# A change to a kernel

A Trainium2 kernel in raw Bass. Each change is traced through the code before it is run; then its result is given, and at the end why.

## The inputs

The reference program's inputs, by name, type and shape:

~~~text
x: float32 [16, 224, 512]
ctx_768: float32 [16, 750, 384]
L0_xattn_Wq: float32 [512, 512]
L0_xattn_bq: float32 [512]
L0_xattn_Wk: float32 [512, 384]
L0_xattn_bk: float32 [512]
L0_xattn_Wv: float32 [512, 384]
L0_xattn_bv: float32 [512]
L0_xattn_Wo: float32 [512, 512]
L0_xattn_bo: float32 [512]
L0_ffn_w1: float32 [8, 512, 256]
L0_ffn_b1: float32 [8, 256]
L0_ffn_w2: float32 [8, 256, 512]
L0_ffn_b2: float32 [8, 512]
L0_ffn_centroids: float32 [8, 512]
L0_ffn_w_route: float32 [8, 512]
~~~

## The kernel

This version passes the check below. Parts that the changes do not touch are left out, as marked.

~~~python
from contextlib import ExitStack
import concourse.bass as bass
from concourse import mybir
F32 = mybir.dt.float32
F32R = mybir.dt.float32r
ALU = mybir.AluOpType
ACT = mybir.ActivationFunctionType
AX = mybir.AxisListType
P = 128
B, NQ, D = 16, 224, 512
NKV, C = 750, 384
H, HD = 16, 32
SCALE = 1.0 / float(HD) ** 0.5
# ... lines 14 to 25 left out
RSQRT_SEED = float(0x5F3759DF)
RSQRT_STEPS = 12
SCRATCH = {}
def rsqrt(dve, done, before, src, eps, guard, v, y, tmp, first=0, last=RSQRT_STEPS):
    steps = [lambda: dve.tensor_scalar(v, src, eps, None, guard),
             lambda: dve.tensor_scalar(y.bitcast(I32), v.bitcast(I32), 1, None, ALU.logical_shift_right),
             lambda: dve.tensor_scalar(y.bitcast(I32), y.bitcast(I32), -1.0, RSQRT_SEED, ALU.mult, ALU.add)]
    for _ in range(3):
        steps += [lambda: dve.tensor_tensor(out=tmp, in0=y, in1=y, op=ALU.mult),
                  lambda: dve.scalar_tensor_tensor(out=tmp, in0=tmp, scalar=-0.5, in1=v, op0=ALU.mult, op1=ALU.mult),
                  lambda: dve.scalar_tensor_tensor(out=y, in0=tmp, scalar=1.5, in1=y, op0=ALU.add, op1=ALU.mult)]
# ... lines 37 to 51 left out
MAXIMA = ("X0", "X1", "X2")
# ... lines 53 to 58 left out
E, DE = 8, 256
# ... lines 60 to 64 left out
TILES = (2 * B * NQ + E * (P - 1)) // P
LC = TILES + 1
DUMP = B * NQ
W_PIECES = 2 * E
PE_LOW = 6
DVE_LOW = W_PIECES - PE_LOW
ACT_EARLY = E + 3
XG, YO = 6, 4
CHUNK = 8
CHUNKS = TT // CHUNK
HALF_TOKENS = B * NQ // 2
WIDE = D + 4
MASKED = -1e30
GAP_STEP = 8
C_LOADS = 4 + GH
def bank_plan():
    order = [("xT0", 0, 0), ("xT1", 0, 1), ("rw", 0, 2)]
    for g in range(-2, GROUPS + LAST):
        t, b = g % NG, g // NG
        if t == 0:
            order += [("X0", g + 1, None), ("K0", g + 2, 4), ("V4", b, 0), ("Q", g + 2, 4), ("X1", g + 1, None),
                      ("den", g - 1, 4), ("K1", g + 2, 0), ("V5", b, 1), ("Q", g + 3, 4), ("X2", g + 1, None),
# ... lines 87 to 94 stand in the diff
        elif t == 3:
            order += [("Q", g + 2, 1), ("mT", g, 2), ("V1", b + 1, 3), ("X0", g + 1, None), ("K0", g + 2, 4),
                      ("X1", g + 1, None), ("K1", g + 2, 4), ("yT0", b - 1, 1), ("yT1", b - 1, 0),
                      ("den", g - 1, 2), ("V2", b + 1, 4), ("X2", g + 1, None), ("V3", b + 1, 4),
                      ("mT", g + 1, 1)]
        if g == GROUPS - 1:
            order.append(("b1", 0, MB - 1))
    by_group = ("Q", "K0", "K1", "den", "mT") + MAXIMA
    units, ahead, used, reduced = {}, {}, [0] * MB, [0] * MB
    for kind, n, bank in order:
        if not 0 <= n < (GROUPS if kind in by_group else B):
            continue
        if kind in MAXIMA:
# ... lines 108 to 117 left out
def expert_phase(nc, x1_d, w1, b1, w2, b2, centroids, w_route, ident_d, gates_dram, out):
    x, ctxT, wqT, bq, wkT, bk, wvT, bv, woT, bo, ident, x1 = SCRATCH["attention"]
    with ExitStack() as es:
# ... lines 121 to 133 left out
        rows = nc.dram_tensor("rows_d", (2 * DUMP + YO, WIDE), F32, kind="Internal").ap()
# ... lines 135 to 167 left out
        here[0] = zone_end = max(here[0], zone_c + 4 * E * D + 2 * (2 * TT * P + TT * LC))
        bq_s, bk_s, bv_s = sb("bq_s", [P, NG]), sb("bk_s", [P, NG]), sb("bv_s", [P, NG])
        id_s = sb("id_s", [P, P])
# ... lines 171 to 181 left out
        assert here[0] <= nc.sbuf_top
        in_a, end_a = region(start)
        w1_h, w1_l = in_a("w1_h", [P, E, DC, DE], F32R), in_a("w1_l", [P, E, DC, DE], F32R)
        b1_hl, ones_r = in_a("b1_hl", [P, E, DE], F32R), in_a("ones_r", [P, P], F32R)
        b1_s, lane = in_a("b1_s", [P, 2 * E]), in_a("lane", [P, 1])
        iota, token, upper_half = in_a("iota", [P, P]), in_a("token", [P, TT]), in_a("upper_half", [P, TT])
        token16 = in_a("token16", [P, TT], F16)
        assert end_a[0] <= last_at
        table_t, table_x = in_a("table_t", [P, LC], I32), in_a("table_x", [P, LC], I32)
        which, which_i = in_a("which", [1, LC]), in_a("which_i", [1, LC], I32)
        count, tiles_f = in_a("count", [P, E], I32), in_a("tiles_f", [P, E])
        ends, bases = in_a("ends", [P, E]), in_a("bases", [P, E])
        need = in_a("need", [1, YO, LC], I32)
        low, high = in_a("low", [P, 2, TT], F16), in_a("high", [P, 2, TT], F16)
        above = in_a("above", [P, LC])
        empty, slot_f, later = in_a("empty", [P, LC]), in_a("slot_f", [P, LC]), in_a("later", [P, LC])
        assert end_a[0] <= zone_b
        in_b, end_b = region(zone_b)
        w2_l, w2_h = in_b("w2_l", [P, E, 2, D], F32R), in_b("w2_h", [P, E, 2, D], F32R)
        after_w2 = end_b[0]
        xg, y_raw = in_b("xg", [P, XG, WIDE]), in_b("y_raw", [P, 2, D])
        hid, hTs = in_b("hid", [P, 2, DE]), in_b("hTs", [P, 2, 2, 2, P], F32R)
        assert end_b[0] <= zone_c
        in_q, end_q = region(q_own_at)
        b1_th, b1_tl = in_q("b1_th", [2 * E, P], F32R), in_q("b1_tl", [2 * E, P], F32R)
        assert end_q[0] <= q_own_at + 2 * NQ * 4
        in_t, end_t = region(after_w2)
        zero, gate4 = in_t("zero", [YO, WIDE]), in_t("gate4", [P, TT, 2, 4])
        first_of_at = end_t[0]
        first_of, cand = in_t("first_of", [P, TT, E]), in_t("cand", [P, TT, E])
# ... lines 212 to 214 left out
        going = in_t("going", [P, E, 2 * TT])
        totals_at = end_t[0]
        run, prod, slot = in_t("run", [P, E, 2 * TT]), in_t("prod", [P, E, 2 * TT]), in_t("slot", [P, E, 2 * TT])
        after_totals = end_t[0]
        spot, spot_i, low_i = in_t("spot", [P, 2, TT]), in_t("spot_i", [P, 2, TT], I32), in_t("low_i", [P, 2, TT], I32)
        row16, tile16 = in_t("row16", [P, P, CHUNK], F16), in_t("tile16", [P, LC, TT], F16)
        hot_tok1 = in_t("hot_tok1", [P, LC, TT], F16)
        assert end_t[0] <= zone_c
        in_l, end_l = region(zone_c - 96)
        late_v, late_y, late_t = in_l("late_v", [P, 2, QT]), in_l("late_y", [P, 2, QT]), in_l("late_t", [P, 2, QT])
        assert end_t[0] <= zone_c - 96 and end_l[0] <= zone_c
        in_e, end_e = region(totals_at)
        hot_eq = in_e("hot_eq", [P, LC, TT], F16)
        assert end_e[0] <= after_totals
        in_p, end_p = region(first_of_at)
        past, landed = in_p("past", [1, LC, E - 1]), in_p("landed", [1, LC])
        assert end_p[0] <= most_at
        in_c, end_c = region(zone_c)
        b2_all = in_c("b2_all", [P, E, D])
        xTs_at = end_c[0]
        xTs = in_c("xTs", [P, 2, 2, DC, P], F32R)
        y_out = in_c("y_out", [P, YO, D])
        assert end_c[0] <= zone_end
        in_h, end_h = region(xTs_at)
        hot_row, hot_tok0 = in_h("hot_row", [P, 2 * CHUNKS, P, CHUNK], F16), in_h("hot_tok0", [P, LC, TT], F16)
        hot_tok = (hot_tok0, hot_tok1)
        in_m, end_m = region(xTs_at + 2 * CHUNKS * P * CHUNK)
        minus_one = in_m("minus_one", [P, P], F32R)
        assert end_h[0] <= zone_end
        S = es.enter_context(nc.psum_tensor("S", [P, SB, 512], F32))
        O = es.enter_context(nc.psum_tensor("O", [P, 512], F32))
# ... lines 246 to 253 left out
        x_in, res_in, x1_out, xn_out = sem("x_in"), sem("res_in"), sem("x1_out"), sem("xn_out")
# ... lines 255 to 275 left out
        made, zeroed, masks = sem("made"), sem("zeroed"), sem("masks")
        b1_hi, b1_both = sem("b1_hi"), sem("b1_both")
        gate_out, need_done, safe = sem("gate_out"), sem("need_done"), sem("safe")
# ... lines 279 to 281 left out
        route, gap_exp = sem("route"), sem("gap_exp")
        place, sums_full = sem("place"), sem("sums_full")
# ... lines 284 to 290 left out
        added = [sem(f"added{n}") for n in range(YO)]
# ... lines 292 to 308 left out
        def wait_full(eng, kind, n):
            bank, count, _ = UNITS[kind, n]
            eng.wait_ge(misc_full[bank], count + 1)
# ... lines 312 to 337 left out
        with nc.Block() as block:
            @block.sync
            def _(sp):
# ... lines 341 to 347 left out
                def load_x(b):
                    if b:
                        wait_full(sp, "xT1", b - 1)
                    sp.dma_start(x_ln[0:QP, :, :], xv[b]).then_inc(x_in, 16)
                def load_res(b):
                    if b == B - 1:
                        wait_full(sp, "xT1", b)
# ... lines 355 to 370 left out
                def store_x1(b):
# ... lines 372 to 375 left out
                    sp.dma_start(x1v[b], residual_of(b)[0:QP, :, :]).then_inc(x1_out, 16)
# ... lines 377 to 404 left out
                def stack_k_low(g):
# ... lines 406 to 409 left out
                    wait_free(sp, "K1", g)
# ... lines 411 to 425 left out
                def put_max(g):
                    if not 0 <= g < GROUPS:
                        return
                    wait_free(sp, "mT", g)
# ... lines 430 to 435 left out
                for dst, src in ((id_s[:, :], ident), (bq_s[:, :], bq), (bv_s[:, :], bv),
# ... lines 437 to 450 left out
                def before(g):
# ... lines 452 to 456 left out
                    if g == GROUPS:
                        sp.wait_ge(zeroed, 1)
# ... lines 459 to 501 left out
                wait_full(sp, "O1", B - 1)
                sp.dma_start(b2_all[:, :, :], b2.rearrange("(a e) n -> a e n", a=1).broadcast_to([P, E, D])
                             ).then_inc(b2_in, 16)
                sp.wait_ge(route, 15)
                for i in range(2):
                    sp.dma_start(gates_of[i], gate4[0:QP, :, i, :]).then_inc(gate_out, 16)
                sp.wait_ge(need_done, 1)
                for i in range(1, TILES):
                    counts = [sp.value_load(need[0:1, n, i:i + 1], min_val=16, max_val=16 * (TILES + 1)) for n in range(YO)]
                    for n in range(YO):
                        sp.wait_ge(added[n], counts[n])
                    sp.sem_inc(safe, 1)
                sp.wait_ge(x1_out, 16 * B)
                for n in range(YO):
                    sp.wait_ge(added[n], 16 * (len(range(n, TILES, YO)) + 1))
            @block.gpsimd
            def _(pool):
# ... lines 519 to 524 left out
                def add_step(g, i):
# ... lines 526 to 531 left out
                    if i == 0:
                        if g >= 2:
                            wait_full(pool, "den", g - 2)
                        pool.tensor_tensor(out=total, in0=tiles[0], in1=tiles[1], op=ALU.add).then_inc(sum_step, 1)
                    else:
                        pool.wait_ge(sum_step, 5 * g + i)
                        pool.tensor_tensor(out=total, in0=total, in1=tiles[half], op=ALU.add).then_inc(sum_step, 1)
# ... lines 539 to 542 left out
                def add_bo(b):
# ... lines 544 to 549 left out
                    for qt in range(QT):
                        x = residual_of(b)[0:QP, qt, :]
                        pool.tensor_tensor(out=x, in0=x, in1=bo_s[0:QP, :], op=ALU.add).then_inc(bo_added, 1)
                def ln_rsqrt(b):
# ... lines 554 to 559 left out
                    pool.tensor_scalar(ve[0:QP, :], mv[0:QP, :, 1], EPS, None, ALU.add).then_inc(newton, 1)
# ... lines 561 to 568 left out
                    pool.tensor_scalar(rtmp[0:QP, :], rtmp[0:QP, :], -0.5, 1.5, ALU.mult, ALU.add).then_inc(newton, 1)
# ... lines 570 to 573 left out
                def y_rsqrt(b):
# ... lines 575 to 581 left out
                    pool.tensor_scalar(v, m[:, :, 1], EPS, None, ALU.add).then_inc(newton2, 1)
# ... lines 583 to 590 left out
                    pool.tensor_scalar(tmp, tmp, -0.5, 1.5, ALU.mult, ALU.add).then_inc(newton2, 1)
# ... lines 592 to 602 left out
                    pool.tensor_scalar(sq, sq, float(D), NORM_EPS2, ALU.mult, ALU.max).then_inc(newton2, 1)
# ... lines 604 to 610 left out
                    pool.tensor_scalar(tmp, tmp, -0.5, 1.5, ALU.mult, ALU.add).then_inc(newton2, 1)
# ... lines 612 to 622 left out
                def constants():
                    wait_full(pool, "K1", GROUPS - 1)
# ... lines 625 to 631 left out
                    pool.memset(b1_hl[:, :, :].bitcast(F32), 0.0).then_inc(zeroed, 1)
                def after(g):
# ... lines 634 to 639 left out
                    wait_full(pool, "den", GROUPS - 1)
                    pool.memset(zero[:, :], 0.0).then_inc(zeroed, 1)
                    pool.memset(gate4[:, :, :, :], 0.0).then_inc(zeroed, 1)
# ... lines 643 to 650 left out
                    pool.iota(tile16[:, :, :], [[1, LC], [0, TT]], base=0, channel_multiplier=0,
# ... lines 652 to 654 left out
                    pool.tensor_tensor(out=token16[:, :], in0=token[:, :], in1=upper_half[:, :], op=ALU.add).then_inc(made, 1)
# ... lines 656 to 694 left out
                def add_rows(i):
# ... lines 696 to 698 left out
                    pool.indirect_dma_start(out=out[:, :],
                                            out_offset=bass.IndirectOffsetOnAxis(ap=table_t[:, i:i + 1], axis=0),
                                            in_=y_out[:, i % YO, :], in_offset=None, bounds_check=DUMP - 1,
                                            oob_is_err=False, compute_op=ALU.add).then_inc(added[i % YO], 16)
                pool.wait_ge(zeroed, 3)
                for n in range(YO):
                    pool.dma_start(rows[2 * DUMP + n:2 * DUMP + n + 1, :], zero[n:n + 1, :]).then_inc(added[n], 16)
                for n in range(YO):
                    pool.wait_ge(added[n], 16)
                pool.wait_ge(gate_out, 32)
                pool.wait_ge(x1_out, 16 * B)
# ... lines 710 to 718 left out
            def _(act):
                def w_split(dst, raw, scale, n):
                    act.wait_ge(w_in[n], 16)
                    act.activation(*heads_apart(dst, raw, n), ACT.Copy, scale=scale).then_inc(w_hi, 1)
                def ctx_hi_part(b, c):
                    act.wait_ge(ctx_in[c], 16 * (b + 1))
                    if b and c == 0:
                        wait_full(act, "K1", NG * b - 1)
                        wait_full(act, "V5", b - 1)
                    act.activation(ctx_h[:, c, :], ctx_r[:, c, :], ACT.Copy).then_inc(ctx_hi, 1)
# ... lines 729 to 732 left out
                def ln_apply(b):
# ... lines 734 to 736 left out
                    for qt in range(QT):
                        act.activation(x_ln[0:QP, qt, :], x_ln[0:QP, qt, :], ACT.Identity, bias=shift[0:QP, qt:qt + 1],
                                       scale=rstd[0:QP, qt:qt + 1]).then_inc(xn_done, 1)
                def xT_part(b, i):
# ... lines 741 to 745 left out
                    act.activation(xT_h[:, 2 * i:2 * i + 2, :],
                                   bank_of(f"xT{i}", b)[:, 0:2 * NQ].rearrange("p (c n) -> p c n", c=2),
                                   ACT.Copy).then_inc(xT_hi, 1)
# ... lines 749 to 767 left out
                def v_out(b, kt):
# ... lines 769 to 776 left out
                    act.activation(v01[0:KP, kt, :], bank[0:KP, 0:2 * P], ACT.Copy)
                    act.activation(v23[0:KP, b % 2, kt, :], bank[0:KP, 2 * P:4 * P],
                                   ACT.Copy).then_inc(freed(f"V{kt}", b), 1)
                def max_out(g):
                    if not 0 <= g < GROUPS:
                        return
                    wait_full(act, "mT", g)
                    if g:
                        act.wait_ge(m_in, 16 * g)
                    act.activation(mneg[:, :], bank_of("mT", g)[0:GH * QT, 0:QP], ACT.Copy, scale=-1.0).then_inc(freed("mT", g), 1)
# ... lines 787 to 797 left out
                def o_copy(g):
# ... lines 799 to 803 left out
                    act.activation(o_s[:, :], O[:, 0:NQ], ACT.Copy).then_inc(ocopy_done, 1)
                def o_hi(g):
                    if not 0 <= g < GROUPS:
                        return
                    wait_free(act, "den", g)
                    if g >= OS:
                        wait_full(act, "O1", (g - OS) // NG)
                    act.activation(oT_h[:, g % OS, :], o_s[:, :], ACT.Identity,
                                   bias=bv_s[:, g % NG:g % NG + 1]).then_inc(oh_done, 1)
                def keep_parts(b):
                    if not 0 <= b < B:
                        return
                    wait_full(act, "lgs", b)
                    if b:
                        wait_full(act, "lg", b - 1)
                    act.activation(lg_parts[:, :], bank_of("lgs", b)[:, 0:NQ], ACT.Copy).then_inc(freed("lgs", b), 1)
                def y_apply(b):
# ... lines 821 to 823 left out
                    if b < B - 1:
                        act.wait_ge(x1_out, 16 * (b + 1))
# ... lines 826 to 829 left out
                    for qt in range(QT):
                        act.activation(x_res[0:QP, qt, :], residual_of(b)[0:QP, qt, :], ACT.Identity, bias=shift2[0:QP, qt:qt + 1],
                                       scale=scales[:, qt:qt + 1]).then_inc(yn_done, 1)
                def yT_part(b, i):
# ... lines 834 to 838 left out
                    act.activation(y_T[:, 2 * i:2 * i + 2, :],
                                   bank_of(f"yT{i}", b)[:, 0:2 * NQ].rearrange("p (c n) -> p c n", c=2),
                                   ACT.Copy).then_inc(freed(f"yT{i}", b), 1)
# ... lines 842 to 851 left out
                xT_part(0, 1)
                w_split(wv_h, raw_v, 1.0, 2)
                wait_full(act, "rw", 0)
                act.activation(rw_sums[0:QP, :], bank_of("rw", 0)[0:QP, 2 * E * DC:2 * E * (DC + 1)], ACT.Copy)
                act.activation(rw[:, :, 0:2 * E], bank_of("rw", 0)[:, 0:2 * E * DC].rearrange("p (c e) -> p c e", e=2 * E),
                               ACT.Copy).then_inc(freed("rw", 0), 1)
                w_split(wo_h, raw_o, 1.0, 3)
                act.wait_ge(consts, CONSTS)
                def rest_part(k):
                    act.wait_ge(rest_full, k + 1)
                    act.activation(pieces[DVE_LOW + k][2], (HP, Y)[k % 2], ACT.Copy).then_inc(rest_out, 1)
                def w_part(n):
# ... lines 864 to 871 stand in the diff
                    if g == GROUPS:
                        act.wait_ge(kst_in[1], 48 * GH * (GROUPS // 2))
                        act.wait_ge(qst_in[1], 48 * (GROUPS // 2))
# ... lines 875 to 881 stand in the diff
                    exps(g, 0)
                    v_out(b, 4)
                    exps(g, 1)
                    q_hi(g + 2)
                    exps(g, 2)
                    exps(g, 3)
                    ln_apply(b + 1)
                    exps(g, 4)
                    o_copy(g - 1)
                    exps(g, 5)
                    k_hi(g + 2, 1)
                    v_out(b, 5)
                    exps(g, 6)
# ... lines 895 to 901 stand in the diff
                    exps(g, 10)
                    exps(g, 11)
                def second(g, b):
                    k_hi(g + 2, 0)
                    exps(g, 0)
                    exps(g, 1)
                    xT_part(b + 1, 0)
                    o_copy(g - 1)
                    exps(g, 2)
                    exps(g, 3)
                    ctx_high(b + 1)
                    k_hi(g + 2, 1)
# ... lines 914 to 941 left out
                def fourth(g, b):
# ... lines 943 to 945 left out
                    exps(g - 1, 10)
                    exps(g - 1, 11)
                    if b < B:
                        y_apply(b - 1)
                    exps(g, 0)
                    k_hi(g + 2, 0)
                    exps(g, 1)
                    exps(g, 2)
                    exps(g, 3)
                    k_hi(g + 2, 1)
                    o_copy(g - 1)
                    yT_part(b - 1, 0)
# ... lines 958 to 963 stand in the diff
                    v_out(b + 1, 2)
                    exps(g, 7)
                    exps(g, 8)
                    o_hi(g - 1)
                    exps(g, 9)
                    max_out(g + 1)
                    v_out(b + 1, 3)
                    exps(g, 10)
                    exps(g, 11)
# ... lines 973 to 980 stand in the diff
                w_part(ACT_EARLY + 2)
                act.wait_ge(route, GAP_STEP)
                act.activation(gap[0:QP, :], gap[0:QP, :], ACT.Exp).then_inc(gap_exp, 1)
                rest_part(1)
                for n in range(ACT_EARLY + 3, W_PIECES):
                    w_part(n)
                for k in range(2, PE_LOW):
                    rest_part(k)
                def x_high(i):
                    act.wait_ge(t_full, i + 1)
                    if i >= 2:
                        act.wait_ge(h_full, i - 1)
                    act.activation(xTs[:, 0, i % 2, :, :], XT[:, i % 2, :].rearrange("p (c n) -> p c n", n=P),
                                   ACT.Copy).then_inc(xh_done, 1)
# ... lines 995 to 999 left out
                def h_high(i):
# ... lines 1001 to 1003 left out
                    act.activation(hTs[:, 0, i % 2, :, :], ht(i)[:, 0:DE].rearrange("p (c n) -> p c n", n=P),
                                   ACT.Copy).then_inc(hh_done, 1)
                def y_scale(i):
                    act.wait_ge(y_read, i + 1)
                    act.wait_ge(added[i % YO], 16 * (i // YO + 1))
                    act.wait_ge(g_in[i % XG], 16 * (i // XG + 1))
                    act.activation(y_out[:, i % YO, :], y_raw[:, i % 2, :], ACT.Identity,
                                   scale=xg[:, i % XG, D:D + 1]).then_inc(y_done, 1)
# ... lines 1012 to 1024 left out
            def _(dve):
                def w_rest(dst, hi, raw, scale, n):
# ... lines 1027 to 1032 left out
                    dve.scalar_tensor_tensor(out=low, in0=source, scalar=scale, in1=hi[:, :, :],
# ... lines 1034 to 1053 left out
                def q_lo(g):
# ... lines 1055 to 1057 left out
                    dve.scalar_tensor_tensor(out=ql_s[:, g % 2, :], in0=bank_of("Q", g)[:, 0:NQ],
                                             scalar=bq_s[:, g % NG:g % NG + 1], in1=qh_s[:, g % 2, :], op0=ALU.add,
                                             op1=ALU.subtract).then_inc(freed("Q", g), 1)
                def k_lo(g, i):
# ... lines 1062 to 1065 left out
                    dve.scalar_tensor_tensor(out=kl_s[:, g % 2, off:off + w], in0=bank_of(f"K{i}", g)[:, 0:w],
                                             scalar=bk_s[:, g % NG:g % NG + 1], in1=kh_s[:, g % 2, off:off + w],
                                             op0=ALU.add, op1=ALU.subtract).then_inc(freed(f"K{i}", g), 1)
                def maximum(g, m):
# ... lines 1070 to 1075 left out
                    if u < QT:
                        dve.tensor_reduce(mx_parts[0:QP, pair, u, 0:1], M[0:QP, pair, 0:FIRST_KEYS], AX.X,
# ... lines 1078 to 1080 left out
                    dve.tensor_reduce(mx_parts[0:QP, pair, :, 1], both, AX.X, ALU.max).then_inc(max_done, 1)
                def top(g):
                    if not 0 <= g < GROUPS:
                        return
                    if g:
                        wait_full(dve, "mT", g - 1)
                    dve.wait_ge(max_done, 2 * XU * (g + 1))
                    dve.tensor_reduce(mx[0:QP, :], mx_parts[0:QP].rearrange("p j q k -> p (j q) k"), AX.X,
                                      ALU.max).then_inc(top_done, 1)
                def invert(g):
                    if not 0 <= g < GROUPS:
                        return
                    wait_full(dve, "den", g)
                    den = bank_of("den", g)[:, 0:NQ]
                    dve.reciprocal(den, den).then_inc(inverted, 1)
                def normalise(g):
# ... lines 1097 to 1100 left out
                    dve.tensor_tensor(out=o_s[:, :], in0=o_s[:, :], in1=bank_of("den", g)[:, 0:NQ],
                                      op=ALU.mult).then_inc(freed("den", g), 1)
                def o_lo(g):
# ... lines 1104 to 1106 left out
                    dve.scalar_tensor_tensor(out=oT_l[:, g % OS, :], in0=o_s[:, :], scalar=bv_s[:, g % NG:g % NG + 1],
                                             in1=oT_h[:, g % OS, :], op0=ALU.add, op1=ALU.subtract).then_inc(ol_done, 1)
                def residual(b, qt):
# ... lines 1110 to 1114 left out
                    dve.tensor_tensor(out=x, in0=bank_of(f"O{qt}", b)[0:QP, :], in1=x,
                                      op=ALU.add).then_inc(freed(f"O{qt}", b), 1)
                def late_root(b):
# ... lines 1118 to 1121 left out
                    dve.tensor_scalar(v[:, 0, :], var, EPS, None, ALU.add).then_inc(newton2, 1)
                    dve.wait_ge(newton2, n + 1)
                    dve.reciprocal(tmp[:, 0, :], v[:, 0, :]).then_inc(newton2, 1)
# ... lines 1125 to 1127 left out
                    dve.tensor_scalar(v[:, 1, :], tmp[:, 0, :], float(D), NORM_EPS2, ALU.mult, ALU.max).then_inc(newton2, 1)
# ... lines 1129 to 1151 left out
                def last_logits(qt):
# ... lines 1153 to 1162 left out
                    dve.scalar_tensor_tensor(out=kept, in0=pull[0:QP, 0:E], scalar=late_y[0:QP, 1, qt:qt + 1],
                                             in1=pull[0:QP, E:2 * E], op0=ALU.mult, op1=ALU.add
# ... lines 1165 to 1167 left out
                def keep_logits(b, qt):
# ... lines 1169 to 1179 left out
                    dve.scalar_tensor_tensor(out=kept, in0=both[:, 0:E], scalar=length[0:QP, qt:qt + 1], in1=kept,
                                             op0=ALU.mult, op1=ALU.add).then_inc(freed("lg", b) if qt else lg_copied, 1)
# ... lines 1182 to 1188 left out
                dve.tensor_reduce(pick[:, :], id_s[:, :].rearrange("p (c n) -> p n c", n=HD)[:, 0:2 * E, :], AX.X,
                                  ALU.add).then_inc(consts, 1)
                dve.wait_ge(cent_ss, 1)
                rsqrt(dve, newton_c, 0, css[:, :], NORM_EPS2, ALU.max, cve[:, :], cinv[:, :], ctmp[:, :])
                dve.tensor_scalar(rc[0:E, :], rc[0:E, :], cinv[:, 0:1], None, ALU.mult).then_inc(cent_done, 1)
                dve.wait_ge(cent_done, 1)
                dve.tensor_reduce(rw_sum[:, :], rc[:, :], AX.X, ALU.add).then_inc(cent_done, 1)
                w_rest(wq_l, wq_h, raw_q, SCALE, 1)
                xT_rest(0, 0)
                xT_rest(0, 1)
                w_rest(wv_l, wv_h, raw_v, 1.0, 2)
                w_rest(wo_l, wo_h, raw_o, 1.0, 3)
                def w_part(n):
                    src, hi, lo = pieces[n]
                    dve.wait_ge(ew_hi, n + 1)
# ... lines 1204 to 1215 stand in the diff
                                          ALU.is_le).then_inc(masks, 1)
                def first(g, b):
                    maximum(g + 1, 0)
                    maximum(g + 1, 1)
                    k_lo(g + 2, 0)
                    q_lo(g + 2)
                    maximum(g + 1, 2)
                    invert(g - 1)
                    maximum(g + 1, 3)
                    normalise(g - 1)
                    k_lo(g + 2, 1)
                    maximum(g + 1, 4)
# ... lines 1228 to 1231 left out
                    keep_logits(b - 2, 0)
                    keep_logits(b - 2, 1)
                def second(g, b):
                    maximum(g + 1, 0)
                    maximum(g + 1, 1)
                    k_lo(g + 2, 0)
                    maximum(g + 1, 2)
                    xT_rest(b + 1, 0)
                    maximum(g + 1, 3)
                    invert(g - 1)
                    k_lo(g + 2, 1)
                    normalise(g - 1)
# ... lines 1244 to 1250 stand in the diff
                    top(g + 1)
                    residual(b - 1, 1)
                def third(g, b):
                    maximum(g + 1, 0)
                    maximum(g + 1, 1)
                    k_lo(g + 2, 0)
                    maximum(g + 1, 2)
                    y_stats(b - 1)
                    k_lo(g + 2, 1)
                    o_lo(g - 2)
                    maximum(g + 1, 3)
                    q_lo(g + 2)
# ... lines 1263 to 1286 left out
                def over_e(ap):
                    return ap.unsqueeze(2).broadcast_to([QP, TT, E])
# ... lines 1289 to 1291 left out
                gp, g1, g2 = gap[0:QP, :], gate4[0:QP, :, 0, 0], gate4[0:QP, :, 1, 0]
                dve.wait_ge(made, 5)
                wait_free(dve, "lg", B - 1)
                dve.tensor_reduce(m1, lg, AX.X, ALU.max).then_inc(route, 1)
                dve.wait_ge(route, 1)
                dve.tensor_tensor(out=cd, in0=lg, in1=over_e(m1), op=ALU.is_equal).then_inc(route, 1)
                dve.wait_ge(route, 2)
                dve.tensor_tensor(out=cd, in0=cd, in1=ranks, op=ALU.mult).then_inc(route, 1)
                dve.wait_ge(route, 3)
                dve.tensor_reduce(bs, cd, AX.X, ALU.max).then_inc(route, 1)
                dve.wait_ge(route, 4)
                dve.tensor_tensor(out=p1, in0=cd, in1=over_e(bs), op=ALU.is_equal).then_inc(route, 1)
                dve.wait_ge(route, 5)
                dve.scalar_tensor_tensor(out=lg, in0=p1.bitcast(F32), scalar=MASKED, in1=lg, op0=ALU.mult,
                                         op1=ALU.add).then_inc(route, 1)
                dve.wait_ge(route, 6)
                dve.tensor_reduce(m2, lg, AX.X, ALU.max).then_inc(route, 1)
                dve.wait_ge(route, 7)
                dve.tensor_tensor(out=gp, in0=m2, in1=m1, op=ALU.subtract).then_inc(route, 1)
                dve.tensor_tensor(out=cd, in0=lg, in1=over_e(m2), op=ALU.is_equal).then_inc(route, 1)
                dve.wait_ge(route, 9)
                dve.tensor_tensor(out=cd, in0=cd, in1=ranks, op=ALU.mult).then_inc(route, 1)
                dve.wait_ge(route, 10)
# ... lines 1315 to 1334 stand in the diff
                                       0.0, ALU.mult, ALU.add).then_inc(place, 1)
                dve.wait_ge(place, 1)
                dve.tensor_scalar(count[0:QP], runs[:, :, 2 * TT - 1], float(P - 1), None, ALU.add).then_inc(place, 1)
                dve.wait_ge(place, 2)
                dve.tensor_scalar(count[0:QP], count[0:QP], 7, None, ALU.logical_shift_right).then_inc(place, 1)
                dve.wait_ge(place, 3)
                dve.tensor_copy(tiles_f[0:QP], count[0:QP]).then_inc(place, 1)
                dve.wait_ge(place, 4)
                dve.tensor_tensor_scan(ends_q, going[0:QP, 0:E, 1], tiles_f[0:QP], 0.0, ALU.mult, ALU.add).then_inc(place, 1)
                dve.wait_ge(place, 5)
                dve.tensor_tensor(out=bases_q, in0=ends_q, in1=tiles_f[0:QP], op=ALU.subtract).then_inc(place, 1)
                dve.wait_ge(place, 6)
                dve.scalar_tensor_tensor(out=prods, in0=bases_q.unsqueeze(2).broadcast_to([QP, E, 2 * TT]),
                                         scalar=float(P), in1=runs, op0=ALU.mult, op1=ALU.add).then_inc(place, 1)
# ... lines 1349 to 1354 left out
                dve.tensor_reduce(spot[0:QP].rearrange("p i t -> p (i t)"), by_k(slots), AX.X, ALU.add).then_inc(place, 1)
# ... lines 1356 to 1360 left out
                dve.tensor_scalar(spot_i[0:QP], spot_i[0:QP], 7, None, ALU.logical_shift_right).then_inc(place, 1)
# ... lines 1362 to 1365 left out
                def find_columns(i):
                    if i:
                        dve.wait_ge(col_done, 2 * i)
                    dve.tensor_tensor(out=hot_eq[0:QP], in0=tile16[0:QP],
                                      in1=high[0:QP, i, :].unsqueeze(1).broadcast_to([QP, LC, TT]),
                                      op=ALU.is_equal).then_inc(col_done, 1)
                    dve.wait_ge(col_done, 2 * i + 1)
                    dve.tensor_tensor(out=hot_tok[i][0:QP], in0=hot_eq[0:QP],
                                      in1=token16[0:QP, :].unsqueeze(1).broadcast_to([QP, LC, TT]),
                                      op=ALU.mult).then_inc(col_done, 1)
                def find_rows(i, c):
                    tt, n = slice(CHUNK * c, CHUNK * (c + 1)), CHUNKS * i + c
# ... lines 1378 to 1383 stand in the diff
                    find_columns(i)
                    if i:
# ... lines 1386 to 1391 stand in the diff
                dve.wait_ge(place, 16)
# ... lines 1393 to 1410 stand in the diff
                dve.tensor_scalar(later[:, :], seconds, 0.0, None, ALU.not_equal).then_inc(table_step, 1)
                dve.wait_ge(table_step, 1)
                dve.tensor_tensor(out=slot_f[:, :], in0=seconds, in1=slot_f[:, :], op=ALU.add).then_inc(table_step, 1)
                dve.wait_ge(table_step, 3)
                dve.tensor_scalar(empty[:, :], slot_f[:, :], 0.0, float(DUMP - HALF_TOKENS), ALU.is_equal,
                                  ALU.mult).then_inc(table_step, 1)
                dve.tensor_scalar(above[:, :], slot_f[:, :], 0.0, None, ALU.is_gt).then_inc(table_step, 1)
                dve.wait_ge(table_step, 4)
                dve.scalar_tensor_tensor(out=slot_f[:, :], in0=slot_f[:, :], scalar=float(HALF_TOKENS), in1=empty[:, :],
                                         op0=ALU.add, op1=ALU.add).then_inc(table_step, 1)
                dve.wait_ge(table_step, 6)
                dve.tensor_tensor(out=slot_f[:, :], in0=slot_f[:, :], in1=above[:, :], op=ALU.subtract).then_inc(table_step, 1)
                dve.wait_ge(table_step, 7)
                dve.tensor_copy(table_t[:, :], slot_f[:, :]).then_inc(table_step, 1)
                dve.scalar_tensor_tensor(out=table_x[:, :], in0=slot_f[:, :], scalar=2.0, in1=later[:, :],
# ... lines 1426 to 1432 stand in the diff
                    dve.tensor_tensor(out=xTs[:, 1, i % 2, :, :], in0=XT[:, i % 2, :].rearrange("p (c n) -> p c n", n=P),
                                      in1=xTs[:, 0, i % 2, :, :], op=ALU.subtract).then_inc(xl_done, 1)
                def h_low(i):
                    dve.wait_ge(hh_done, i + 1)
                    dve.tensor_tensor(out=hTs[:, 1, i % 2, :, :],
                                      in0=ht(i)[:, 0:DE].rearrange("p (c n) -> p c n", n=P),
                                      in1=hTs[:, 0, i % 2, :, :], op=ALU.subtract).then_inc(hl_done, 1)
                def expert_of(i):
                    return dve.value_load(which_i[0:1, i:i + 1], min_val=0, max_val=E - 1)
                def y_bias(i, e):
                    dve.wait_ge(y_full, i + 1)
                    if i >= 2:
                        dve.wait_ge(y_done, i - 1)
                    dve.tensor_tensor(out=y_raw[:, i % 2, :], in0=Y[:, i % 2, :], in1=b2_all[:, e, :],
                                      op=ALU.add).then_inc(y_read, 1)
                dve.wait_ge(which_done, 1)
                x_low(0)
# ... lines 1450 to 1455 stand in the diff
                        x_low(i + 2)
                    y_bias(i, e)
                    if i + 1 < TILES:
                        e = expert_of(i + 1)
                        h_low(i + 1)
            @block.tensor
            def _(pe):
                def claim(kind, n):
                    bank, count, reduced = UNITS[kind, n]
                    if count:
                        pe.wait_ge(misc_free[bank], count)
                    if reduced:
                        pe.wait_ge(max_done, reduced)
                    return M[:, bank, :], misc_full[bank]
                def transpose_x(b, i):
# ... lines 1471 to 1474 left out
                    for c in range(2):
                        for qt in range(QT):
                            o = c * NQ + qt * QP
                            last = pe.transpose(out[:, o:o + QP], x_ln[0:QP, qt, P * (2 * i + c):P * (2 * i + c + 1)],
                                                id_s[0:QP, 0:QP])
                    last.then_inc(full, 1)
                def transpose_y(b, i):
# ... lines 1482 to 1485 left out
                    if b == B - 1:
                        source = residual_of(b)
                        wait_free(pe, "O0", b)
                        wait_free(pe, "O1", b)
                    else:
                        pe.wait_ge(yn_done, QT * (b + 1))
                    for c in range(2):
                        for qt in range(QT):
                            o = c * NQ + qt * QP
                            last = pe.transpose(out[:, o:o + QP],
                                                source[0:QP, qt, P * (2 * i + c):P * (2 * i + c + 1)],
                                                id_s[0:QP, 0:QP])
# ... lines 1498 to 1530 left out
                def project_q(g):
# ... lines 1532 to 1534 left out
                    if g % NG == 0:
                        wait_free(pe, "xT0", g // NG)
                        wait_free(pe, "xT1", g // NG)
# ... lines 1538 to 1580 left out
                def transpose_max(g):
                    if not 0 <= g < GROUPS:
                        return
                    out, full = claim("mT", g)
                    pe.wait_ge(top_done, g + 1)
                    pe.transpose(out[0:GH * QT, 0:QP], mx[0:QP, :], id_s[0:QP, 0:QP]).then_inc(full, 1)
# ... lines 1587 to 1617 left out
                def denominators(g):
                    if not 0 <= g < GROUPS:
                        return
                    out, full = claim("den", g)
# ... lines 1622 to 1654 left out
                pe.matmul(out[0:QP, 2 * E * DC:2 * E * (DC + 1)], rw_sum[:, :].broadcast_to([2 * E, QP]), id_s[0:2 * E, 0:2 * E],
                          start=True, stop=True)
                for c in range(DC):
                    last = pe.transpose(out[:, 2 * E * c:2 * E * (c + 1)], rc[:, P * c:P * (c + 1)],
                                        id_s[0:2 * E, 0:2 * E])
# ... lines 1660 to 1663 left out
                def after(g):
                    if g == GROUPS - 1:
                        pe.wait_ge(eb_in, 16)
                        out, full = claim("b1", 0)
                        pe.transpose(out[0:2 * E, 0:P], b1_s[:, :], id_s[:, :]).then_inc(full, 1)
# ... lines 1669 to 1789 left out
                def rest_part(k):
                    _, hi, lo = pieces[DVE_LOW + k]
                    banks, out = ((GH - 1, GH), HP) if k % 2 == 0 else ((0, 1), Y)
                    pe.wait_ge(ew_hi, DVE_LOW + k + 1)
# ... lines 1794 to 1798 left out
                    for h in range(2):
                        pe.matmul(out[:, h, :], id_s[:, :], lo[:, h, :].bitcast(F32), start=True, stop=False)
                        last = pe.matmul(out[:, h, :], minus_one[:, :], hi[:, h, :], start=False, stop=True)
                    last.then_inc(rest_full, 1)
                pe.wait_ge(masks, 2)
                for k in range(2):
                    rest_part(k)
                pe.wait_ge(route, 12)
# ... lines 1807 to 1811 left out
                for i in range(2):
                    pe.wait_ge(col_done, 2 * (i + 1))
                    for c in range(CHUNKS):
                        pe.wait_ge(row_done, CHUNKS * i + c + 1)
                        for k in range(CHUNK * c, CHUNK * (c + 1)):
                            last = pe.matmul(ht(i)[:, 0:LC], hot_row[0:QP, CHUNKS * i + c, :, k % CHUNK],
                                             hot_tok[i][0:QP, :, k], start=k == 0, stop=k == TT - 1)
                        last.then_inc(hot_used, 1)
                def fold_x(i):
# ... lines 1821 to 1824 left out
                    for c in range(DC):
                        last = pe.transpose(XT[:, i % 2, P * c:P * (c + 1)], xg[:, i % XG, P * c:P * (c + 1)], id_s[:, :])
# ... lines 1827 to 1838 left out
                def fold_h(i):
# ... lines 1840 to 1842 left out
                    for j in range(2):
                        last = pe.transpose(ht(i)[:, P * j:P * (j + 1)], hid[:, i % 2, P * j:P * (j + 1)], id_s[:, :])
# ... lines 1845 to 1867 left out
                pe.wait_ge(ew_lo, DVE_LOW)
# ... lines 1869 to 1914 left out
~~~

## The check

Each version is built for the chip and then run in the instruction-level simulator with its race detector on. The run must end, and the outputs must be finite and agree with the reference within bounds. A version can fail by a data race, a semaphore race, a deadlock, NaN or inf, wrong values, a read of memory that it has not written, or a refusal by the build. The simulator fills memory that was never written with NaN and refuses most reads of bytes that still belong to an earlier tile. The race detector takes semaphore waits and drains, with what follows from them, as order. Queue order serves between TensorE's matmuls and transposes, except in the row-tile case below; on another engine it does not order a compute instruction's write after an earlier compute instruction's read, whatever the distance. It also counts as data races, when nothing orders them, two engines on one PSUM bank and 32-partition quadrant, reads included; two matmuls from different row tiles of one tiling mode into one bank and quadrant; and two Pool instructions in which different Q7 cores both read or both write the same 16 partitions, the cores being counted from each operand's start partition. A wait on an engine's compute instruction covers its earlier compute instructions. Most reads of SBUF or PSUM bytes last written under another tensor's name are refused, padding included.

## Change 1, to the kernel above

~~~diff
--- before.py
+++ after.py
@@ -87,8 +87,8 @@
                       ("lgs", b - 2, 1), ("mT", g + 1, 3), ("lg", b - 2, 4)]
         elif t == 1:
             order += [("X0", g + 1, None), ("K0", g + 2, 4), ("X1", g + 1, None), ("xT0", b + 1, 4),
-                      ("K1", g + 2, 1), ("den", g - 1, 0), ("O0", b - 1, 4), ("X2", g + 1, None),
-                      ("O1", b - 1, 4), ("xT1", b + 1, 0), ("mT", g + 1, 2), ("X0", g + 2, None)]
+                      ("K1", g + 2, 1), ("den", g - 1, 0), ("O0", b - 1, 4 if b < B else 0), ("X2", g + 1, None),
+                      ("O1", b - 1, 4 if b < B else 2), ("xT1", b + 1, 0), ("mT", g + 1, 2), ("X0", g + 2, None)]
         elif t == 2:
             order += [("K0", g + 2, 4), ("X1", g + 1, None), ("K1", g + 2, 4), ("Q", g + 2, 0), ("V0", b + 1, 4),
                       ("X2", g + 1, None), ("den", g - 1, 4)]
@@ -864,8 +864,13 @@
                     src, hi, lo = pieces[n]
                     act.wait_ge(ew_in[n], 16)
                     act.activation(hi, lo.bitcast(F32), ACT.Copy).then_inc(ew_hi, 1)
+                def negate_identity():
+                    wait_full(act, "O1", B - 1)
+                    act.activation(minus_one[:, :], id_s[:, :], ACT.Copy, scale=-1.0).then_inc(masks, 1)
                 def after(g):
                     if g == GROUPS - 1:
+                        for n in range(3):
+                            w_part(n)
                         wait_full(act, "b1", 0)
                         act.wait_ge(x_full, XU * GROUPS)
                         act.activation(b1_th[:, :], bank_of("b1", 0)[0:2 * E, 0:P], ACT.Copy).then_inc(b1_hi, 1)
@@ -875,7 +880,7 @@
                         act.wait_ge(pv_done, 3 * GROUPS)
                         wait_full(act, "den", GROUPS - 1)
                         act.wait_ge(b1_both, 32)
-                        for n in range(ACT_EARLY):
+                        for n in range(3, ACT_EARLY):
                             w_part(n)
                 def first(g, b):
                     k_hi(g + 2, 0)
@@ -895,7 +900,8 @@
                     exps(g, 7)
                     o_hi(g - 1)
                     q_hi(g + 3)
-                    keep_parts(b - 2)
+                    if b - 2 < B - 1:
+                        keep_parts(b - 2)
                     max_out(g + 1)
                     exps(g, 8)
                     exps(g, 9)
@@ -958,6 +964,8 @@
                     exps(g, 4)
                     yT_part(b - 1, 1)
                     if b == B:
+                        negate_identity()
+                        keep_parts(b - 1)
                         y_apply(b - 1)
                     exps(g, 5)
                     exps(g, 6)
@@ -973,8 +981,6 @@
                 for g in range(-2, GROUPS + LAST):
                     (first, second, third, fourth)[g % NG](g, g // NG)
                     after(g)
-                wait_full(act, "O1", B - 1)
-                act.activation(minus_one[:, :], id_s[:, :], ACT.Copy, scale=-1.0).then_inc(masks, 1)
                 for n in range(ACT_EARLY, ACT_EARLY + 2):
                     w_part(n)
                 rest_part(0)
@@ -1204,12 +1210,13 @@
                     dve.tensor_tensor(out=lo, in0=lo.bitcast(F32), in1=hi, op=ALU.subtract).then_inc(ew_lo, 1)
                 def after(g):
                     if g == GROUPS - 1:
+                        w_part(0)
+                        w_part(1)
                         dve.wait_ge(b1_hi, 1)
                         dve.tensor_tensor(out=b1_tl[:, :], in0=bank_of("b1", 0)[0:2 * E, 0:P], in1=b1_th[:, :],
                                           op=ALU.subtract).then_inc(freed("b1", 0), 1)
                     if g == GROUPS:
-                        for n in range(4):
-                            w_part(n)
+                        w_part(2)
                     if g == GROUPS + 2:
                         dve.wait_ge(made, 8)
                         dve.tensor_scalar(behind[:, :], iota[:, :], float(DUMP + 1), lane[:, 0:1], ALU.add,
@@ -1244,7 +1251,7 @@
                     residual(b - 1, 0)
                     if b == B:
                         y_stats_half(B - 1, 0)
-                        w_part(4)
+                        w_part(3)
                     maximum(g + 1, 4)
                     maximum(g + 1, 5)
                     xT_rest(b + 1, 1)
@@ -1315,20 +1322,13 @@
                 dve.tensor_reduce(bs, cd, AX.X, ALU.max).then_inc(route, 1)
                 dve.wait_ge(route, 11)
                 dve.tensor_tensor(out=p2, in0=cd, in1=over_e(bs), op=ALU.is_equal).then_inc(route, 1)
-                dve.wait_ge(gap_exp, 1)
-                dve.wait_ge(zeroed, 3)
-                dve.wait_ge(x1_out, 16 * B)
-                dve.tensor_scalar(g1, gp, 1.0, None, ALU.add).then_inc(route, 1)
-                dve.wait_ge(route, 13)
-                dve.reciprocal(g1, g1).then_inc(route, 1)
-                dve.wait_ge(route, 14)
-                dve.tensor_tensor(out=g2, in0=gp, in1=g1, op=ALU.mult).then_inc(route, 1)
                 def by_k(ap):
                     return ap.rearrange("p e k -> p k e")
                 sums = XT[0:QP, 1, 0:2 * TT * E]
                 behinds = XT[0:QP, 0, 0:2 * TT * E].rearrange("p (e k) -> p e k", e=E)
                 ends_q, bases_q = ends[0:QP], bases[0:QP]
                 runs, prods, slots = run[0:QP], prod[0:QP], slot[0:QP]
+                dve.wait_ge(x1_out, 16 * B)
                 dve.wait_ge(sums_full, 1)
                 dve.wait_ge(made, 8)
                 dve.tensor_tensor_scan(runs.rearrange("p e k -> p (e k)"), going[0:QP].rearrange("p e k -> p (e k)"), sums,
@@ -1378,6 +1378,14 @@
                     dve.tensor_tensor(out=hot_row[0:QP, n], in0=row16[0:QP],
                                       in1=low[0:QP, i, tt].unsqueeze(1).broadcast_to([QP, P, CHUNK]),
                                       op=ALU.is_equal).then_inc(row_done, 1)
+                def find_gates():
+                    dve.wait_ge(gap_exp, 1)
+                    dve.wait_ge(zeroed, 3)
+                    dve.tensor_scalar(g1, gp, 1.0, None, ALU.add).then_inc(route, 1)
+                    dve.wait_ge(route, 13)
+                    dve.reciprocal(g1, g1).then_inc(route, 1)
+                    dve.wait_ge(route, 14)
+                    dve.tensor_tensor(out=g2, in0=gp, in1=g1, op=ALU.mult).then_inc(route, 1)
                 dve.wait_ge(made, 12)
                 dve.wait_ge(xn_out, 32 * B)
                 for i in range(2):
@@ -1386,6 +1394,8 @@
                         dve.wait_ge(rest_full, PE_LOW)
                     for c in range(CHUNKS):
                         find_rows(i, c)
+                    if i == 0:
+                        find_gates()
                 dve.tensor_tensor(out=past[:, :, :], in0=iota[0:1, 0:LC].unsqueeze(2).broadcast_to([1, LC, E - 1]),
                                   in1=ends[0:1, 0:E - 1].unsqueeze(1).broadcast_to([1, LC, E - 1]),
                                   op=ALU.is_ge).then_inc(place, 1)
@@ -1393,18 +1403,6 @@
                 dve.tensor_reduce(which[:, :], past[:, :, :], AX.X, ALU.add).then_inc(place, 1)
                 dve.wait_ge(place, 17)
                 dve.tensor_copy(which_i[:, :], which[:, :]).then_inc(which_done, 1)
-                dve.tensor_tensor(out=past[:, :, :], in0=past[:, :, :],
-                                  in1=tiles_f[0:1, 0:E - 1].unsqueeze(1).broadcast_to([1, LC, E - 1]),
-                                  op=ALU.mult).then_inc(place, 1)
-                dve.wait_ge(place, 18)
-                dve.tensor_reduce(landed[:, :], past[:, :, :], AX.X, ALU.add).then_inc(place, 1)
-                dve.wait_ge(place, 19)
-                for n in range(YO):
-                    dve.tensor_scalar(need[:, n, :], landed[:, :], float(YO - 1 - n), None, ALU.add).then_inc(place, 1)
-                dve.wait_ge(place, 19 + YO)
-                dve.tensor_scalar(need[:, :, :], need[:, :, :], 2, None, ALU.logical_shift_right).then_inc(place, 1)
-                dve.wait_ge(place, 20 + YO)
-                dve.tensor_scalar(need[:, :, :], need[:, :, :], 16.0, 16.0, ALU.mult, ALU.add).then_inc(need_done, 1)
                 dve.wait_ge(hot_used, 2 * CHUNKS)
                 firsts, seconds = ht(0)[:, 0:LC], ht(1)[:, 0:LC]
                 dve.tensor_copy(slot_f[:, :], firsts).then_inc(table_step, 1)
@@ -1426,7 +1424,7 @@
                                          op0=ALU.mult, op1=ALU.add).then_inc(table_step, 1)
                 dve.wait_ge(table_step, 9)
                 dve.tensor_copy(settled[:, :], ones[:, 0:1]).then_inc(table_done, 1)
-                for n in range(5, DVE_LOW):
+                for n in range(4, DVE_LOW):
                     w_part(n)
                 def x_low(i):
                     dve.wait_ge(xh_done, i + 1)
@@ -1450,6 +1448,18 @@
                 e = expert_of(0)
                 x_low(1)
                 h_low(0)
+                dve.tensor_tensor(out=past[:, :, :], in0=past[:, :, :],
+                                  in1=tiles_f[0:1, 0:E - 1].unsqueeze(1).broadcast_to([1, LC, E - 1]),
+                                  op=ALU.mult).then_inc(place, 1)
+                dve.wait_ge(place, 18)
+                dve.tensor_reduce(landed[:, :], past[:, :, :], AX.X, ALU.add).then_inc(place, 1)
+                dve.wait_ge(place, 19)
+                for n in range(YO):
+                    dve.tensor_scalar(need[:, n, :], landed[:, :], float(YO - 1 - n), None, ALU.add).then_inc(place, 1)
+                dve.wait_ge(place, 19 + YO)
+                dve.tensor_scalar(need[:, :, :], need[:, :, :], 2, None, ALU.logical_shift_right).then_inc(place, 1)
+                dve.wait_ge(place, 20 + YO)
+                dve.tensor_scalar(need[:, :, :], need[:, :, :], 16.0, 16.0, ALU.mult, ALU.add).then_inc(need_done, 1)
                 dve.wait_ge(b2_in, 16)
                 for i in range(TILES):
                     if i + 2 < TILES:
~~~

### Trace

1. Hunks in order.
 - bank_plan, t==1: for b == B, O0 of batch 15 goes to M bank 0 and O1 to bank 2 instead of 4.
 - ACT helper `negate_identity` (minus_one, masks), and ACT `after(GROUPS-1)` runs w_part(0..2) before the b1 copy.
 - ACT `after(GROUPS)`: w_part range becomes 3..10.
 - ACT `first`: keep_parts(15) is skipped.
 - ACT `fourth`, b == B: negate_identity, keep_parts(15), then y_apply(15).
 - ACT tail: the old minus_one copy is removed.
 - DVE `after`: w_part 0 and 1 at GROUPS-1, w_part 2 at GROUPS. `second`: w_part(3). Later loop starts at 4.
 - DVE gate arithmetic (gap, gate4, route 13..15) moves into find_gates, called after the i == 0 rows. The wait on x1_out moves ahead of the scan.
 - DVE need chain (past, landed, need, place 18 onward, need_done) moves from before the table steps to after `h_low(0)`.

2. Banks. H = 16 heads of 32 in 128 partitions give NG = 4, and B = 16 gives GROUPS = 64. At g = 65, K0, K1 and den of 64 or more are dropped by `if not 0 <= n`. O0 15 therefore has bank 0 and O1 15 bank 2 with no neighbour from this t. Claims and frees come from UNITS, through `pe.wait_ge(misc_free[bank], count)` and the `reduced` wait. transpose_y(15) waits for both frees by name. Closed as far as printed.

3. Weight pieces. ACT now runs n = 0,1,2, then 3..10, 11,12, 13..15: every n once, in order, so ew_hi still counts pieces. DVE runs 0,1 / 2 / 3 / 4..9, so ew_lo still reaches DVE_LOW = 10. Could DVE w_part(0) ahead of `dve.wait_ge(b1_hi, 1)` close a cycle? It needs ew_hi 1 and 2, and ACT issues those before its b1 wait. Whether ew_in 0..2 arrive before b1_hi, and which attention tensors lie under w1_h, is in left-out lines. No finding there.

4. minus_one keeps its wait, `wait_full(act, "O1", B - 1)`, which PE meets in g = 65 while ACT asks at g = 67. PE waits masks 2, and the two increments are this one and the DVE is_le, in either order. Its bytes start 2*4*128*8 = 8192 past xTs_at. Each hot_row block is 128*8*2 = 2048 bytes, so it lies in block 4, first written at i = 1 after `dve.wait_ge(rest_full, PE_LOW)`. Closed for the later overwrite.

5. keep_parts(15) at g = 67 waits for lgs 15, which PE produces after the yT parts of batch 15. Both `yT_part(b - 1, ...)` calls precede it on ACT. Only y_apply(15) is now behind it, and transpose_y(15) reads `residual_of(b)`, not y_apply's result. The wait on lg 14 is met at g = 64. The remaining producers of lgs are left out; no cycle shows.

6. find_gates. p2 raises route to 12, then g1 makes 13, reciprocal 14, g2 15, each wait matching. gap_exp needs route 8 and ACT's rest_part(0), and PE gives rest_full 1 after masks 2, not after any row or column count. SP's wait for route 15 is met before need_done. Pool overwrites gate4 only after `pool.wait_ge(gate_out, 32)`, hence after g2. hot_eq lies from totals_at, above gate4 and going. Closed, apart from gap's own address, which is left out.

7. Need chain: are past and landed still intact at their new place? Addresses, relative to after_w2:
 - `in_b` continues there with xg [P, 6, 516] fp32: slot 0 is 0..2064, slot 1 is 2064..4128, slot 2 is 4128..6192.
 - `in_t, end_t = region(after_w2)`: zero takes 516*4 = 2064, and gate4 takes TT*2*4*4. With TT = 3584/112 = 32 that is 1024. So first_of_at = 3104, with zero padded to 2080.
 - `in_p, end_p = region(first_of_at)`: past is [1, 64, 7] fp32. TILES = (7168 + 1016)//128 = 63, so LC = 64, and past takes 1792 bytes: 3104..4896. landed takes 4896..5152.
 Partition 0 of past thus shares 3104..4128 with xg slot 1 and 4128..4896 with slot 2. landed lies in slot 2. Small alignment padding would not separate them.

8. Who writes xg by then? The gathers are in left-out Pool lines, but the consumers fix the order. `x_low(1)` waits xh_done 2. ACT x_high(1) waits `t_full` 2. PE's fold_x(1) transposes `xg[:, 1 % XG, P*c:P*(c+1)]` over all 128 partitions, columns 0..511. Those bytes, 2064..4112, must hold tile 1's gathered rows to be useful, and on partition 0 they include 3104..4112 of past. The DVE order is x_low(0), expert_of(0), x_low(1), h_low(0), and only then `in0=past[:, :, :]`. So the gather of slot 1 has landed before past is read.

9. Could past be rewritten in between? Its write is the `is_ge` instruction before `dve.wait_ge(place, 16)`. After it come only the `which` reduce, the table steps and w_parts. The new chain reads past without writing it again first. In the old place the chain ended before table_done, ahead of any gather driven by the tables. Could Pool hold the gather back until need_done? Then x_low(1) would never pass, since need_done now follows x_low(1) on the same engine. Either way this place does not survive.

10. The read at place 18 therefore covers bytes last written under the name xg, which the check refuses. The tail of past and the write to landed also meet slot 2, whose gather is likely in flight. That would be a data race, but the order of that gather rests on left-out Pool lines. The slot 1 overwrite is certain. The inputs tiles_f and need lie in the `in_a` region below zone_b, clear of xg.

11. Weighing. Banks, weight counts, masks and gates close on printed lines. The need chain does not: past was overlaid by xg slot 1 before its delayed read. A race on slot 2 is the near alternative, and wrong need counts would follow only if the read were allowed. The forecast is a refused read of another tensor's bytes in the first `past` multiply after `h_low(0)`.

Verdict before the run: it reads memory that it has not written, or goes out of bounds (chance of passing: 4 in 100).

### Result

The version failed with a data race.

~~~text
RaceCondition: Single-core race (core 0)
READ(past_173) without proper synchronization with prior op WRITE(xg_142) that updates g_in2 to 16, but this READ only waited on g_in2 >= 0. The prior op is SDMA packets on SWDGE queue 0 (qPoolDynamic) engines 0,1,2,3,4,5,6,7,8,9,10,11,12,13,14,15 (#6 on engine 0).
Prior Instruction I-6939 :  PL DMACopy out=[dt.float32@xg_142_set+1032:[[3096, 128], [1, 516]]] in=[dt.float32@rows_d_set:[[516, 7172], [1, 516]], dt.int32@table_x_126_set+2:[[64, 128], [1, 1]], R[Pool_last_index_6937]] queue=qPoolDynamic mode=Copy oob_is_err=True cce_op=AluOpType.bypass single_packet=False ant_dge_precooked=False  update:S[g_in2]+=16
Current Instruction I-14999 : DVE TensorTensor out=[dt.float32@past_173_set:[[448, 1], [1, 448]]] in=[dt.float32@past_173_set:[[448, 1], [1, 448]], dt.float32@tiles_f_130_set:[[8, 1], [0, 64], [1, 7]]] op=AluOpType.mult  update:S[place]++1
~~~

## Trying a fix

Step 10 named this race as the alternative. Offset `+1032` elements is byte 4128, xg slot 2, whose gather raises `g_in2`; `past` spans 3104..4896, and its moved multiply never waits for that. The deferred chain needs scratch outside xg, including for `landed`.

~~~diff
--- before.py
+++ after.py
@@ -227,7 +227,4 @@
         hot_eq = in_e("hot_eq", [P, LC, TT], F16)
         assert end_e[0] <= after_totals
-        in_p, end_p = region(first_of_at)
-        past, landed = in_p("past", [1, LC, E - 1]), in_p("landed", [1, LC])
-        assert end_p[0] <= most_at
         in_c, end_c = region(zone_c)
         b2_all = in_c("b2_all", [P, E, D])
@@ -235,4 +232,5 @@
         xTs = in_c("xTs", [P, 2, 2, DC, P], F32R)
         y_out = in_c("y_out", [P, YO, D])
+        past, landed = in_c("past", [1, LC, E - 1]), in_c("landed", [1, LC])
         assert end_c[0] <= zone_end
         in_h, end_h = region(xTs_at)
@@ -1397,4 +1395,5 @@
                     if i == 0:
                         find_gates()
+                dve.wait_ge(hot_used, CHUNKS)
                 dve.tensor_tensor(out=past[:, :, :], in0=iota[0:1, 0:LC].unsqueeze(2).broadcast_to([1, LC, E - 1]),
                                   in1=ends[0:1, 0:E - 1].unsqueeze(1).broadcast_to([1, LC, E - 1]),
~~~

After `y_out`, 16384 bytes past `xTs_at`, `zone_end` leaves 4096 bytes and the two tiles take 2048. Of the printed expert buffers they cover only `hot_tok0`, which PE finishes reading at `hot_used` 4; its i == 0 matmuls need only earlier DVE work, so the added wait closes no cycle. No printed expert buffer reuses those bytes. The risks are a left-out user of that tail or of `in_p`, and a later fault that the race hid. Chance of passing: 84 in 100.

The patched version passed the check.

The run confirms that the race is gone and that no second fault showed under the check; the patched version was not run on a chip. The patch cures the fault: both `past` and `landed` leave xg's bytes, and the chain stays deferred. It gives up an overlap: `past` and `which` now wait for PE's first half. "need only earlier DVE work" is false: PE's `rest_part` calls before those matmuls also wait for ACT's `ew_hi`.

## Why change 1 failed

The deciding rule is the check's: when two agents access the same bytes and at least one writes them, waits or drains, with what follows from them, must order the accesses. Before the multiply DVE has waited for xh_done 2 and hh_done 1, which cover tiles 0 and 1 only. In the passing kernel the chain ran before the `table_done` increment, and the gathers need the finished tables (Pool's wait is left out).

A chip would be harmed. By the code, slot 1's gather has already replaced bytes 3104..4128 of `past`. The counts that feed `need` come out wrong. The write-back also damages row 0 of tile 1: PE has already transposed its columns 0..511, but `y_scale(1)` reads its gate, at 4112, only later. The chip's result was not run.

The trace in hindsight. Steps 7 to 9 reached the overlay of `past` by `xg`. The "only" in step 9's list is too narrow: the `which_i` copy, `x_low` and `h_low` also run before the moved multiply, but none of them writes `past`. The forecast failed in step 10, which says of slot 2 that "the order of that gather rests on left-out Pool lines", and in step 11, which ranked the race below the slot 1 overwrite.

The printed DVE stream already points to the race: the furthest tile waits before the multiply are `dve.wait_ge(xh_done, i + 1)` with i = 1 and `dve.wait_ge(hh_done, i + 1)` with i = 0. No printed wait there is for slot 2's landing; PE's order is left out, and the message settles it. With XG = 6 the first six gathers also reuse no slot, so reuse gives no reason to hold this one back.

The same waits order slot 1's gather, so slot 1 gives no race, only another tensor's bytes. Both faults meet in one instruction, and the run shows the race reported. Which complaint would come without slot 2 was not run. The patched version has neither, since both scratch tiles now lie behind `y_out`.

To carry over. When a computation is moved past the point where its scratch bytes are handed to another tensor, list every slot of the new owner that overlaps and check which fills are ordered against the moved accesses, by a direct wait or drain, or by what follows from one. A fill with no order from waits or drains is a race, and it can be what is reported even where a neighbouring slot was overwritten in order. A fill ordered before the moved read is no race, but the scratch value is gone all the same.
